# A change to a kernel

A Trainium2 kernel in raw Bass. Each change is traced through the code before it is run; then its result is given, and at the end why.

## The inputs

From the reference program:

~~~python
kernel_name = 'mk_xattn_ffn_d1_seqx_r8_1d90e1'
~~~

The reference program's inputs, by name, type and shape:

~~~text
x: float32 [4, 256, 256]
ctx_512: float32 [4, 256, 64]
mask_SxS2_bk1: bool [256, 256]
mask_BxS2_bf0: bool [4, 256]
L0_xattn_Wq: float32 [64, 64]
L0_xattn_bq: float32 [64]
L0_xattn_Wk: float32 [64, 64]
L0_xattn_bk: float32 [64]
L0_ffn_Wr: float32 [64, 256]
L0_ffn_router_bias: float32 [64]
L0_ffn_affinity: float32 [64, 4]
L0_ffn_te_W1: float32 [128, 256]
L0_ffn_te_b1: float32 [128]
L0_ffn_te_W2: float32 [4, 128]
L0_ffn_te_b2: float32 [4]
L0_ffn_Wg: float32 [64, 256, 64]
L0_ffn_Wu: float32 [64, 256, 64]
L0_ffn_Wd: float32 [64, 64, 256]
L0_ffn_Sg: float32 [2, 256, 256]
L0_ffn_Su: float32 [2, 256, 256]
L0_ffn_Sd: float32 [2, 256, 256]
~~~

## The kernel

This version passes the check below. Parts that the changes do not touch are left out, as marked.

~~~python
from contextlib import ExitStack
import concourse.bass as bass
from concourse import mybir
F32 = mybir.dt.float32
F16 = mybir.dt.float16
BF16 = mybir.dt.bfloat16
I32 = mybir.dt.int32
U32 = mybir.dt.uint32
U8 = mybir.dt.uint8
ALU = mybir.AluOpType
ACT = mybir.ActivationFunctionType
AX = mybir.AxisListType
P = 128
B, S, D = 4, 256, 256
H = 64
E, F, K, ND = 64, 64, 4, 4
NSH, HSH = 2, 256
N = B * S
NT = N // P
TPB = S // P
DC = D // P
HB = P // 2
NP = E // 2
MAXG = 64
MAXOV = MAXG // 2
SLOTS = (NP + MAXOV) * P
WE = DC * 2 * F + D // 2
STEP = N
NJ = NT * K
GJ = 2 * K
BIG = 1e30
SENTINEL = -3e38
CHOSEN = 3e38
ROUND = 12582912.0
EPS = 1e-5
U = 4
XB = 4
YB = 4
WB = 4
NC = 8
EARLY = 2
NR = NJ // GJ
LG_BANK = (4, 6)
HEAD = 1
def build_xattn_moe(nc, x, proj, amask, kmask, router, task, b2, rbias, shared, weights, out):
    z_dram = nc.dram_tensor("z_rows", (N, D), F32, kind="Internal").ap()
    y_dram = nc.dram_tensor("y_slots", (SLOTS, D), I32, kind="Internal").ap()
    with ExitStack() as ctx:
        def sb(name, shape, dt=F32):
            return ctx.enter_context(nc.sbuf_tensor(name, shape, dt))
        def sem(name):
            return ctx.enter_context(nc.semaphore(name))
        w_sb = sb("w_sb", [P, E, WE])
        w_over = sb("w_over", [P, WB, 2, WE])
        shared_sb = sb("shared_sb", [P, NSH * 2 * DC * HSH + NSH * DC * D])
        sgu_sb = shared_sb[:, 0:NSH * 2 * DC * HSH].rearrange("p (i g c h) -> p i g c h", i=NSH, g=2, c=DC)
        sd_sb = shared_sb[:, NSH * 2 * DC * HSH:].rearrange("p (q d) -> p q d", d=D)
        proj_sb = sb("proj_sb", [P, N + 2 * H + 2])
        router_sb = sb("router_sb", [P, DC * E + DC * P + ND + 1])
        wr_sb = router_sb[:, 0:DC * E].rearrange("p (c e) -> p c e", c=DC)
# ... lines 61 to 64 left out
        b2_sb = sb("b2_sb", [B, ND])
        rb_sb = sb("rb_sb", [P, E])
        amask_sb = sb("amask_sb", [P, TPB, S], U8)
        kmask_sb = sb("kmask_sb", [P, B * S], U8)
        xs = sb("xs", [P, NT, D])
        z = sb("z", [P, NT, D])
        zT = sb("zT", [P, DC, N])
        hsh = sb("hsh", [P, NSH * DC, N])
        qc = hsh[:, 0:2, :].rearrange("p a n -> p (a n)").rearrange("p (i d) -> p i d", d=D)
        mb = hsh[:, 2:4, :].rearrange("p a (b s) -> p a b s", b=B)
        qkT = sb("qkT", [P, 2, N])
        sgu_v = qkT[:, :, :].rearrange("p a (r n) -> p a r n", r=2)
        sc = sb("sc", [P, 2, TPB, S])
        kneg = z[:, 0:B, :].rearrange("p b t -> p (b t)")
        aneg = z[:, B:B + TPB, :]
        xg = sb("xg", [P, XB, D])
        xgT = sb("xgT", [P, 2, DC, P])
        sg = sb("sg", [P, 2, F])
        hh = sb("hh", [P, 2, 2, F])
        hT = sb("hT", [P, 2, P])
        ysb = sb("ysb", [P, YB, D])
        tok_now = sb("tok_now", [P, XB], U32)
        ident = sb("ident", [P, P])
# ... lines 88 to 115 left out
        marked = proj_sb[:, NT * (E + 4):2 * NT * (E + 4)].rearrange("p (i e) -> p i e", i=NT)
        top8 = sb("top8", [P, NT, 8])
        chosen = sb("chosen", [P, NT, E], BF16)
        logit = sb("logit", [P, NT, E])
        lmax = sb("lmax", [P, NT])
        slotmap = sb("slotmap", [P, NT, E])
        need = sb("need", [E, 2, P])
        need_bf = sb("need_bf", [E, P], BF16)
        code8 = sb("code8", [P, NT, 8])
        code_i = sb("code_i", [P, 5, NJ], I32)
        slot8 = sb("slot8", [P, NT, 8])
        slot_f = sb("slot_f", [P, 6, NJ])
        slot_i = sb("slot_i", [P, 2, NJ], I32)
        slot_h = sb("slot_h", [P, 2, NJ], F16)
        lane_no = (sc[:, :, :, :].rearrange("p a c s -> p (a c s)").bitcast(F16)
                   .rearrange("p (n l j) -> p n l j", n=NR, j=GJ))
        one_hots = hsh[:, 2, :].bitcast(F16).rearrange("p (w n l j) -> p w n l j", w=2, n=2, j=GJ)
        oh_lane, oh_group = one_hots[:, 0], one_hots[:, 1]
        tok = sb("tok", [P, NP], U32)
        tok_over = sb("tok_over", [P, MAXOV + XB], U32)
        cuml = sb("cuml", [E, 1])
        cmp = sb("cmp", [E, MAXG], BF16)
        group_e = sb("group_e", [1, MAXG + 2 * WB], I32)
        turns_f = sb("turns_f", [1, 1])
        turns = sb("turns", [1, 2], I32)
        pick = sb("pick", [P, NJ])
        junk = z[:, 0, :].rearrange("p (n e) -> p n e", e=E)
        zden = sb("zden", [P, 3, NT])
        wgt = sb("wgt", [P, NJ])
        pairs = [ctx.enter_context(nc.psum_tensor(f"pb{2 * i}", [P, 2, 512], F32)) for i in range(4)]
        pb = [pairs[i // 2][:, i % 2, :] for i in range(8)]
# ... lines 147 to 150 left out
        ld_over = [sem(f"ld_over{n}") for n in range(WB)]
# ... lines 152 to 159 left out
        z_out = sem("z_out")
        zT_ps, zT_sb = sem("zT_ps"), sem("zT_sb")
# ... lines 162 to 171 left out
        unit_ps, unit_sb, unit_h = sem("unit_ps"), sem("unit_sb"), sem("unit_h")
        got = [sem(f"got{n}") for n in range(XB)]
        xT_ps, xT_sb, tok_set, gu_ps, silu_ok, h_ok, hT_ps, hT_sb, y_ps, y_sb = (
            sem("xT_ps"), sem("xT_sb"), sem("tok_set"), sem("gu_ps"), sem("silu_ok"), sem("h_ok"), sem("hT_ps"),
            sem("hT_sb"), sem("y_ps"), sem("y_sb"))
        zeroed = sem("zeroed")
        y_out = [sem(f"y_out{n}") for n in range(YB)]
        back = [sem(f"back{n}") for n in range(NC)]
        pick_ok, w_step = sem("pick_ok"), sem("w_step")
        down_ps, mixed, shared_in, out_ok = sem("down_ps"), sem("mixed"), sem("shared_in"), sem("out_ok")
        def x_rows(dram, b):
            return dram[b * S:(b + 1) * S, :].rearrange("(c p) d -> p c d", p=P)
        def turn_count(eng):
            eng.wait_ge(turns_step, 4)
            return eng.value_load(turns[0:1, 0:1], min_val=HEAD + 1, max_val=MAXOV // U)
        def last_turn_end(eng):
            return eng.value_load(turns[0:1, 1:2], min_val=0, max_val=MAXOV - 2 * U) + 2 * U
        units = [(0, 0, 0), (0, 0, 1), (0, 1, 0), (1, 0, 0), (1, 1, 0), (0, 1, 1), (1, 0, 1), (1, 1, 1)]
        block = ctx.enter_context(nc.Block())
        def over_tiles(eng, step, lags, counts):
            def head(s):
                def which(lag):
                    if s < lag:
                        return None
                    q = s - lag
                    return (True, q, q % U, q - q % U) if q < NP else (False, q - NP, q % U, q - q % U - NP)
                return which
            for s in range(NP + HEAD * U):
                step(head(s), s % U, s - s % U - NP, s)
            n_turns, end = counts()
            with eng.Fori(HEAD, n_turns) as turn:
                for k in range(U):
                    step(lambda lag: (False, turn * U + (k - lag), (k - lag) % U, turn * U + (k - lag - (k - lag) % U)), k, turn * U, None)
            for k in range(lags - 1):
                step(lambda lag: (False, end + (k - lag), (k - lag) % U, end + (k - lag - (k - lag) % U)) if k < lag else None, k, end, None)
            return end
        @block.sync
        def _(sp):
            sp.dma_start(proj_sb[0:H, :], proj).then_inc(ld_proj, 16)
            sp.dma_start(xs[:, 0:TPB, :], x_rows(x, 0)).then_inc(ld_x[0], 16)
            sp.dma_start(kmask_sb[:, :], kmask.partition_broadcast(P)).then_inc(ld_kmask, 16)
            sp.dma_start(amask_sb[:, :, :], amask.rearrange("(c p) t -> p c t", p=P)).then_inc(ld_mask, 16)
            for b in range(1, B):
                sp.dma_start(xs[:, TPB * b:TPB * (b + 1), :], x_rows(x, b)).then_inc(ld_x[b], 16)
            sp.dma_start(router_sb[:, :], router).then_inc(ld_router, 16)
            sp.dma_start(aff_sb[:, :], task).then_inc(ld_task, 16)
            sp.dma_start(b2_sb[:, :], b2.partition_broadcast(B)).then_inc(ld_b2, 16)
            sp.dma_start(rb_sb[:, :], rbias.partition_broadcast(P)).then_inc(ld_rb, 16)
            sp.dma_start(shared_sb[:, :], shared).then_inc(ld_shared, 16)
            def load_weights(n):
                sp.dma_start(w_sb[:, 8 * n:8 * (n + 1), :],
                             weights[8 * n:8 * (n + 1), :, :].rearrange("e p n -> p e n")).then_inc(ld_w[n], 16)
            for n in range(4):
                load_weights(n)
            for b in range(B):
                sp.wait_ge(z_ok, TPB * (b + 1))
                sp.dma_start(x_rows(z_dram, b), z[:, TPB * b:TPB * (b + 1), :]).then_inc(z_out, 16)
                load_weights(4 + b)
            def load_over(group, n):
                _, experts = nc.values_load_multi_w_load_instructions(
                    group_e[0:1, bass.ds(group, 2)], engines=[mybir.EngineType.SP], min_val=0, max_val=E - 1,
                    skip_runtime_bounds_check_because="VectorE has bounded the expert of every group by E - 1")
                for g, e in enumerate(experts):
                    sp.dma_start(w_over[:, n, g, :], weights[bass.ds(e, 1), :, :].rearrange("o p n -> p (o n)")).then_inc(ld_over[n], 16)
            for t in range(NP):
                sp.wait_ge(y_sb, t + 1)
                sp.dma_start(y_dram[t * P:(t + 1) * P, :], ysb[:, t % YB, :].bitcast(I32)).then_inc(y_out[t % YB], 16)
                if t in (16, 19, 22, 25):
                    if t == 16:
                        sp.wait_ge(expert_ok, 2)
                    load_over((t - 16) // 3 * 2, (t - 16) // 3)
            n_turns = turn_count(sp)
            def store(turn, k):
                sp.wait_ge(y_sb, turn * U + (NP + k + 1))
                sp.dma_start(y_dram[bass.ds((turn * U + (NP + k)) * P, P), :],
                             ysb[:, k % YB, :].bitcast(I32)).then_inc(y_out[k % YB], 16)
            with sp.Fori(0, n_turns - 1) as turn:
                for k in range(U):
                    store(turn, k)
                    load_over(turn * (2 * U) + 2 * (k + WB), k % WB)
            for k in range(U):
                store(n_turns - 1, k)
            for i in range(NT):
                sp.wait_ge(mixed, (i + 1) * K)
                sp.wait_ge(shared_in, i + 1)
                sp.dma_start(out[i * P:(i + 1) * P, :], xs[:, i, :]).then_inc(out_ok, 16)
            sp.wait_ge(out_ok, 16 * NT)
        @block.gpsimd
        def _(pool):
            g = nc.gpsimd
            g.memset(mhalf[:, :], -0.5).then_inc(const_ok, 1)
            g.memset(warm[:, :], 0.0).then_inc(warm_ok, 1)
            g.memset(ident[:, :], 0.0).then_inc(const_ok, 1)
            g.memset(ones_bf[:, :], 1.0).then_inc(const_ok, 1)
            g.iota(lanes[:, :, :], [[1, P], [0, GJ]], base=0, channel_multiplier=0, allow_small_or_imprecise_dtypes=True).then_inc(const_ok, 1)
            g.iota(tok_no[:, :], [[P, NT]], base=-N, channel_multiplier=1, allow_small_or_imprecise_dtypes=True).then_inc(const_ok, 1)
            g.iota(e_step[:, :], [[STEP, E]], base=0, channel_multiplier=0, allow_small_or_imprecise_dtypes=True).then_inc(step_ok, 1)
            pool.wait_ge(const_ok, 3)
            g.affine_select(out=ident[:, :], in_=ident[:, :], compare_op=ALU.not_equal, fill=1.0, base=0,
                            pattern=[[-1, P]], channel_multiplier=1).then_inc(const_ok, 1)
            g.affine_select(out=tri[:, :], in_=ones_bf[:, :], compare_op=ALU.is_ge, fill=0.0, base=0,
                            pattern=[[1, P]], channel_multiplier=-1).then_inc(const_ok, 1)
            g.memset(tri_less[:, :], float(HB)).then_inc(const_ok, 1)
            pool.wait_ge(const_ok, 8)
            g.affine_select(out=tri_less[:, :], in_=tri_less[:, :], compare_op=ALU.is_gt, fill=0.0, base=0,
                            pattern=[[1, E]], channel_multiplier=-1).then_inc(const_ok, 1)
            def add_masks(b):
                if b == 0:
                    pool.wait_ge(aneg_ok, 1)
                    pool.wait_ge(mask_ok, 1)
                g.tensor_tensor(mb[:, :, b, :], aneg, kneg[:, b * S:(b + 1) * S].unsqueeze(1).broadcast_to([P, TPB, S]),
                                ALU.add).then_inc(mask_ok, 1)
            for b in range(B):
                t = slice(TPB * b, TPB * (b + 1))
                pool.wait_ge(var1, b + 1)
                g.tensor_tensor(rstd1[:, t], veps[:, 0, t], mhalf[:, t], ALU.pow).then_inc(rstd1_ok, 1)
                if b >= 1:
                    add_masks(b - 1)
            add_masks(B - 1)
            g.iota(expert_keys[:, :, :], [[STEP // HB, E], [0, GJ]], base=0, channel_multiplier=0,
                   allow_small_or_imprecise_dtypes=True).then_inc(step_ok, 1)
            for b in range(B):
                pool.wait_ge(var2, b + 1)
                t = slice(TPB * b, TPB * (b + 1))
                g.tensor_tensor(rstd2[:, t], veps[:, 1, t], mhalf[:, t], ALU.pow).then_inc(rstd2_ok, 1)
            pool.wait_ge(lmax_ok, 1)
            g.tensor_tensor(logit[:, :, :], logit[:, :, :], lmax[:, :].unsqueeze(2).broadcast_to([P, NT, E]),
                            ALU.subtract).then_inc(lsub_ok, 1)
            pool.wait_ge(z_out, 16 * B)
            pool.wait_ge(zeroed, 1)
            pool.wait_ge(tok_step, 3)
            for t in range(NP):
                n = t % XB
                if t >= XB:
                    pool.wait_ge(xT_ps, t - XB + 1)
                g.indirect_dma_start(xg[:, n, :], None, z_dram, bass.IndirectOffsetOnAxis(ap=tok[:, t:t + 1], axis=0),
                                     bounds_check=N - 1, oob_is_err=False).then_inc(got[n], 16)
            tile_no = ctx.enter_context(pool.register("tile_no"))
            pool.reg_mov(tile_no, 1)
            def gather(k):
                pool.wait_ge(tok_set, tile_no)
                pool.reg_add(tile_no, tile_no, 1)
                n = k % XB
                g.indirect_dma_start(xg[:, n, :], None, z_dram, bass.IndirectOffsetOnAxis(ap=tok_now[:, n:n + 1], axis=0),
                                     bounds_check=N - 1, oob_is_err=False).then_inc(got[n], 16)
            for k in range(U):
                pool.wait_ge(xT_ps, NP + k - XB + 1)
                gather(k)
            n_turns = turn_count(pool)
            with pool.Fori(1, n_turns) as _:
                for k in range(U):
                    gather(k)
            for n in range(YB):
                pool.wait_ge(y_out[n], n_turns * (16 * U // YB) + 16 * NP // YB)
            last_row = n_turns * (U * P) + (NP * P - 1)
            pool.wait_ge(slotf, 5)
            for j in range(NJ):
                if j >= NC:
                    pool.wait_ge(mixed, j - NC + 1)
                g.indirect_dma_start(z[:, j % NC, :].bitcast(I32), None, y_dram,
                                     bass.IndirectOffsetOnAxis(ap=slot_i[:, 0, j:j + 1].bitcast(U32), axis=0),
                                     bounds_check=last_row, oob_is_err=False).then_inc(back[j % NC], 16)
        def evac_zT(act, b):
            act.wait_ge(zT_ps, b + 1)
            for c in range(DC):
                nc.scalar.activation(zT[:, c, b * S:(b + 1) * S], pb[b][:, c * S:(c + 1) * S], ACT.Identity,
                                     accum_out=zsum[:, c, b:b + 1]).then_inc(zT_sb, 1)
        @block.scalar
        def _(act):
            a = nc.scalar
            for blk in range(2):
                if blk == 1:
                    act.wait_ge(ld_mask, 16)
                    a.activation(aneg, amask_sb[:, :, :], ACT.Identity, scale=-BIG).then_inc(aneg_ok, 1)
                act.wait_ge(proj_ps, blk + 1)
                for w in range(2):
                    a.activation(qkT[0:H, w, blk * 512:(blk + 1) * 512], pb[blk][w * H:(w + 1) * H, :], ACT.Identity,
                                 bias=proj_sb[0:H, N + 2 * H + w:N + 2 * H + w + 1]).then_inc(qk_sb, 1)
            for i in range(NT):
                act.wait_ge(nmr1_ok, i // TPB + 1)
                a.activation(qc[:, i, :], xs[:, i, :], ACT.Identity, bias=nmr1[:, i:i + 1], scale=rstd1[:, i:i + 1]).then_inc(qc_ok, 1)
            def normalise(b):
                act.wait_ge(nmr2_ok, b + 1)
                for c in range(TPB):
                    i = TPB * b + c
                    a.activation(z[:, i, :], xs[:, i, :], ACT.Identity, bias=nmr2[:, i:i + 1], scale=rstd2[:, i:i + 1]).then_inc(z_ok, 1)
            for b in range(B):
                for c in range(TPB):
                    i = TPB * b + c
                    act.wait_ge(nmax_ok, b + 1)
                    a.activation(sc[:, b % 2, c, :], sc[:, b % 2, c, :], ACT.Exp, bias=nmax[:, i:i + 1],
                                 accum_out=ssum[:, i:i + 1]).then_inc(exp_ok, 1)
                if b >= 1:
                    normalise(b - 1)
                if b >= 2:
                    evac_zT(act, b - 2)
            act.wait_ge(warm_ok, 1)
            a.activation(warm[:, 1:2], warm[:, 0:1], ACT.Gelu)
            normalise(B - 1)
            evac_zT(act, B - 2)
            evac_zT(act, B - 1)
            act.wait_ge(h1_ps, 1)
            a.activation(h1[:, :], pb[5][:, 0:B], ACT.Gelu, bias=b1_sb, scale=1.0 / S).then_inc(h1_ok, 1)
            act.wait_ge(task_dve, 3)
            a.activation(tl[:, 1, :], tl[:, 0, :], ACT.Exp, bias=ts_[:, 1:2], accum_out=ts_[:, 2:3]).then_inc(task_exp, 1)
            for half in range(2):
                act.wait_ge(lb_ok, 2 + half)
                a.activation(logit[:, 4 * half:4 * half + 4, :],
                             pb[LG_BANK[half]][:, 0:4 * E].rearrange("p (i e) -> p i e", e=E), ACT.Identity).then_inc(logit_sb, 1)
            act.wait_ge(lsub_ok, 1)
            a.activation(logit[:, :, :], logit[:, :, :], ACT.Exp).then_inc(lexp_ok, 1)
            def unit(n):
                act.wait_ge(unit_ps, n + 1)
                if n >= 2:
                    act.wait_ge(unit_h, n - 1)
                bank = 2 * (n % 2)
                a.activation(sgu_v[:, 0, n % 2, :], pb[bank][:, :], ACT.Silu).then_inc(unit_sb, 1)
                if n < EARLY:
                    a.activation(sgu_v[:, 1, n % 2, :], pb[bank + 1][:, :], ACT.Identity).then_inc(unit_sb, 1)
            def value(r):
                act.wait_ge(lane_ok, r + 1)
                for c in range(GJ // K):
                    i = r * GJ // K + c
                    a.activation(lane_no[:, r, :, c * K:(c + 1) * K], oh_lane[:, r % 2, :, c * K:(c + 1) * K], ACT.Identity,
                                 scale=tok_no[:, i:i + 1]).then_inc(valued, 1)
            unit(0)
            for r in range(NR):
                value(r)
            for n in range(1, EARLY):
                unit(n)
            def step(which, k, first, s):
                tile = which(3)
                if tile:
                    pair, q, m, r = tile
                    n = m % 2
                    at = q if pair else q + NP
                    act.wait_ge(hT_ps, at + 1)
                    if not pair or q >= 2:
                        act.wait_ge(y_ps, at - 1)
                    a.activation(hT[:, n, :], pb[7][:, 0:P], ACT.Identity).then_inc(hT_sb, 1)
                tile = which(1)
                if tile:
                    pair, q, m, r = tile
                    n = m % 2
                    act.wait_ge(gu_ps, q + 1 if pair else q + (NP + 1))
                    if not pair or q >= 2:
                        act.wait_ge(h_ok, q - 1 if pair else q + (NP - 1))
                    a.activation(sg[:, n, :], pb[2 + n][:, 0:F], ACT.Silu).then_inc(silu_ok, 1)
                tile = which(4)
                if tile:
                    pair, q, m, r = tile
                    n = m % YB
                    act.wait_ge(y_ps, q + 1 if pair else q + (NP + 1))
                    if pair and q >= YB:
                        act.wait_ge(y_out[n], 16 * (q // YB))
                    elif not pair:
                        act.wait_ge(y_out[n], r * (16 // YB) + 16 * NP // YB)
                    a.activation(ysb[:, n, :].rearrange("p (c d) -> p c d", c=2), pairs[2][:, :, 0:P], ACT.Identity).then_inc(y_sb, 1)
            over_tiles(act, step, 5, lambda: (turn_count(act), last_turn_end(act)))
            for n in range(EARLY, len(units)):
                unit(n)
        @block.vector
        def _(dve):
            v = nc.vector
            v.memset(xg[:, :, :], 0.0).then_inc(zeroed, 1)
            v.memset(group_e[:, :], 0).then_inc(expert_ok, 1)
            v.memset(tok_over[:, MAXOV:], 0).then_inc(tok_step, 1)
            def stats(b):
                t = slice(TPB * b, TPB * (b + 1))
                dve.wait_ge(ld_x[b], 16)
                for i in range(TPB * b, TPB * (b + 1)):
                    v.bn_stats(st[:, i, :], xs[:, i, :]).then_inc(stat1, 1)
                for i in range(TPB * b, TPB * (b + 1)):
                    dve.wait_ge(stat1, i + 1)
                    v.bn_aggr(mv1[:, i, :], st[:, i, :]).then_inc(mv1_ok, 1)
                dve.wait_ge(mv1_ok, TPB * (b + 1))
                v.tensor_scalar(veps[:, 0, t], mv1[:, t, 1], EPS, None, ALU.add).then_inc(var1, 1)
            def shift1(b):
                t = slice(TPB * b, TPB * (b + 1))
                dve.wait_ge(rstd1_ok, b + 1)
                v.scalar_tensor_tensor(nmr1[:, t], mv1[:, t, 0], -1.0, rstd1[:, t], ALU.mult, ALU.mult).then_inc(nmr1_ok, 1)
            def scores(b):
# ... lines 454 to 467 left out
                dve.wait_ge(score_m, TPB * (b + 1))
                v.tensor_scalar(nmax[:, t], smax[:, t], -1.0, None, ALU.mult).then_inc(nmax_ok, 1)
            def finish(b):
                t = slice(TPB * b, TPB * (b + 1))
# ... lines 472 to 490 left out
            def shift2(b):
                t = slice(TPB * b, TPB * (b + 1))
                dve.wait_ge(rstd2_ok, b + 1)
                v.scalar_tensor_tensor(nmr2[:, t], mv2[:, t, 0], -1.0, rstd2[:, t], ALU.mult, ALU.mult).then_inc(nmr2_ok, 1)
# ... lines 495 to 566 left out
            def one_hot_lanes(r):
                n, cols = r % 2, slice(r * GJ, (r + 1) * GJ)
                if r >= 2:
                    dve.wait_ge(valued, 2 * (r - 1))
                v.tensor_tensor(oh_lane[:, n, :, :], lanes[:, 0:HB, :],
                                slot_h[:, 0, cols].unsqueeze(1).broadcast_to([P, HB, GJ]), ALU.is_equal).then_inc(lane_ok, 1)
            def one_hot_groups(r, keys, base):
                n, cols = r % 2, slice(r * GJ, (r + 1) * GJ)
                if base + r >= 2:
                    dve.wait_ge(listed, base + r - 1)
                v.tensor_tensor(oh_group[:, n, :, :], keys,
                                slot_h[:, 1, cols].unsqueeze(1).broadcast_to([P, MAXG, GJ]), ALU.is_equal).then_inc(group_ok, 1)
            def tokens(dst, src, rounds):
                dve.wait_ge(listed, rounds)
                for g in range(2):
                    v.tensor_scalar(dst[g * HB:(g + 1) * HB, :], src[:, g::2], float(N), None, ALU.add).then_inc(tok_step, 1)
            def needs():
                dve.wait_ge(count_ps, 1)
                v.tensor_scalar(need[:, 0, :], pb[5][0:E, 0:P], float(HB), 1.0 / HB, ALU.max, ALU.mult).then_inc(need_ok, 1)
                dve.wait_ge(need_ok, 1)
                v.tensor_scalar(need[:, 1, :], need[:, 0, :], -0.5 - 0.5 / HB, ROUND, ALU.add, ALU.add).then_inc(need_ok, 1)
                dve.wait_ge(need_ok, 2)
                v.tensor_scalar(need_bf[:, :], need[:, 1, :], -ROUND, None, ALU.add).then_inc(need_ok, 1)
# ... lines 590 to 617 left out
            def turn_numbers():
                dve.wait_ge(base_ps, 2)
                v.tensor_copy(cuml[:, :], pb[5][0:E, 256:257]).then_inc(cmp_ok, 1)
                v.tensor_scalar(turns_f[:, :], pb[5][0:1, 260:261], 0.5 / U, 0.5 - 0.25 / U, ALU.mult, ALU.add).then_inc(turns_step, 1)
                dve.wait_ge(turns_step, 1)
                v.tensor_scalar(turns_f[:, :], turns_f[:, :], ROUND, -ROUND, ALU.add, ALU.add).then_inc(turns_step, 1)
                dve.wait_ge(turns_step, 2)
                v.tensor_scalar(turns[:, 0:1], turns_f[:, :], float(HEAD + 1), None, ALU.max).then_inc(turns_step, 1)
                dve.wait_ge(turns_step, 3)
                v.tensor_scalar(turns[:, 1:2], turns[:, 0:1], -2.0, float(U), ALU.add, ALU.mult).then_inc(turns_step, 1)
                dve.wait_ge(cmp_ok, 1)
                v.tensor_scalar(cmp[:, :], lanes[0:E, 0:MAXG, 0], cuml[:, :], None, ALU.is_ge).then_inc(cmp_ok, 1)
            def group_experts():
                dve.wait_ge(expert_ps, 1)
                dve.wait_ge(expert_ok, 1)
                v.tensor_scalar(group_e[:, 0:MAXG], pb[6][0:1, 320:320 + MAXG], float(E - 1), None, ALU.min).then_inc(expert_ok, 1)
            codes()
            for r in range(NR):
# ... lines 636 to 641 left out
            def pick_choice(j):
                i, k = j // K, j % K
                if j >= 4:
                    dve.wait_ge(pick_ok, j - 3)
                v.scalar_tensor_tensor(junk[:, j % 4, :], slotmap[:, i, :], slot8[:, i, k:k + 1], logit[:, i, :],
                                       ALU.is_equal, ALU.mult, accum_out=pick[:, j:j + 1]).then_inc(pick_ok, 1)
            def weights_of_choices():
                dve.wait_ge(pick_ok, NJ)
                pk = pick[:, :].rearrange("p (i k) -> p i k", k=K)
                v.tensor_reduce(zden[:, 1, :], pk, AX.X, ALU.add).then_inc(w_step, 1)
                dve.wait_ge(w_step, 2)
                v.scalar_tensor_tensor(zden[:, 2, :], zden[:, 0, :], 1e-8, zden[:, 1, :], ALU.mult, ALU.add).then_inc(w_step, 1)
                dve.wait_ge(w_step, 3)
                v.reciprocal(zden[:, 0, :], zden[:, 2, :]).then_inc(w_step, 1)
                dve.wait_ge(w_step, 4)
                v.tensor_tensor(wgt[:, :].rearrange("p (i k) -> p i k", k=K), pk,
                                zden[:, 0, :].unsqueeze(2).broadcast_to([P, NT, K]), ALU.mult).then_inc(w_step, 1)
            def unit(n):
                i, hc, blk = units[n]
                dve.wait_ge(unit_sb, 2 * n + 2 if n < EARLY else EARLY + n + 1)
                u = sgu_v[:, 1, n % 2, :] if n < EARLY else pb[2 * (n % 2) + 1][:, :]
                v.tensor_tensor(hsh[:, 2 * i + hc, blk * 512:(blk + 1) * 512], sgu_v[:, 0, n % 2, :], u,
                                ALU.mult).then_inc(unit_h, 1)
            for n in range(EARLY):
                unit(n)
            def step(which, k, first, s):
                tile = which(0)
                if tile:
                    pair, q, m, r = tile
                    n = m % 2
                    at = q if pair else q + NP
                    dve.wait_ge(xT_ps, at + 1)
                    if not pair or q >= 2:
                        dve.wait_ge(gu_ps, at - 1)
                    v.tensor_copy(xgT[:, n, :, :], pb[n][:, 0:D].rearrange("p (c n) -> p c n", c=DC)).then_inc(xT_sb, 1)
                    if not pair:
                        v.tensor_copy(tok_now[:, m:m + 1], tok_over[:, bass.ds(q + XB, 1)]).then_inc(tok_set, 1)
                tile = which(1)
                if tile:
                    pair, q, m, r = tile
                    n = m % 2
                    at = q if pair else q + NP
                    dve.wait_ge(silu_ok, at + 1)
                    if not pair or q >= 2:
                        dve.wait_ge(hT_ps, at - 1)
                    v.tensor_tensor(hh[:, n, :, :], sg[:, n, :].unsqueeze(1).broadcast_to([P, 2, F]),
                                    pb[2 + n][:, F:2 * F].unsqueeze(1).broadcast_to([P, 2, F]), ALU.mult).then_inc(h_ok, 1)
                if s is None:
                    return
                if s in (1, 2, 3, 4):
                    one_hot_groups(s - 1, lanes[:, MAXG:2 * MAXG, :], NR)
                if s == 9:
                    dve.wait_ge(lexp_ok, 1)
                    dve.wait_ge(z_out, 16 * B)
                    v.tensor_reduce(zden[:, 0, :], logit[:, :, :], AX.X, ALU.add).then_inc(w_step, 1)
                if s == 8:
                    tokens(tok_over[:, 0:MAXOV], pb[6][0:HB, 192:192 + MAXG], 2 * NR)
                    group_experts()
                    dve.wait_ge(tok_step, 5)
                    for n in range(XB):
                        v.tensor_copy(tok_now[:, n:n + 1], tok_over[:, n:n + 1]).then_inc(tok_set, 1)
                if 13 <= s < 29:
                    pick_choice(2 * (s - 13))
                    pick_choice(2 * (s - 13) + 1)
                if s == 29:
                    weights_of_choices()
            over_tiles(dve, step, 2, lambda: (turn_count(dve), last_turn_end(dve)))
            def add_choice(j):
                i, k = j // K, j % K
                dve.wait_ge(back[j % NC], 16 * (j // NC + 1))
                if k:
                    dve.wait_ge(mixed, j)
                if j == NJ - 1:
                    dve.wait_ge(shared_in, NT)
                v.scalar_tensor_tensor(xs[:, i, :], z[:, j % NC, :], wgt[:, j:j + 1], xs[:, i, :],
                                       ALU.mult, ALU.add).then_inc(mixed, 1)
            def add_shared(i):
                dve.wait_ge(down_ps, i + 1)
                dve.wait_ge(mixed, min(K * (i + 1), NJ - 1))
                v.tensor_tensor(xs[:, i, :], pb[4 + i % 4][:, 0:D], xs[:, i, :], ALU.add).then_inc(shared_in, 1)
# ... lines 722 to 736 left out
        def _(pe):
# ... lines 738 to 750 left out
            def logits(b):
                pe.wait_ge(zT_sb, DC * (b + 1))
                if b == 0:
                    pe.wait_ge(ld_router, 16)
                if b % 2 == 0:
                    pe.wait_ge(score_x, LG_BANK[b // 2] - 3)
                for c in range(TPB):
                    i = TPB * b + c
                    for h in range(DC):
                        t.matmul(pb[LG_BANK[b // 2]][:, i % 4 * E:(i % 4 + 1) * E], zT[:, h, i * P:(i + 1) * P], wr_sb[:, h, :],
                                 start=(i % 4 == 0 and h == 0), stop=False, skip_group_check=True)
            def unit(n, g, halves=(0, 1)):
                i, hc, blk = units[n]
                if n == 0 and g == 0 and 0 in halves:
                    pe.wait_ge(ld_shared, 16)
                if 2 <= n < EARLY + 2:
                    pe.wait_ge(unit_sb, 2 * (n - 1))
                elif n >= EARLY + 2:
                    pe.wait_ge(unit_h, n - 1)
                for h in halves:
                    ins = t.matmul(pb[2 * (n % 2) + g][:, :], sgu_sb[:, i, g, h, hc * P:(hc + 1) * P],
                                   zT[:, h, blk * 512:(blk + 1) * 512], start=(h == 0), stop=(h == DC - 1),
                                   skip_group_check=True)
                if g and 1 in halves:
                    ins.then_inc(unit_ps, 1)
# ... lines 776 to 822 left out
            def list_tokens(r, base, col):
                pe.wait_ge(group_ok, base + r + 1)
                pe.wait_ge(valued, 2 * (r + 1))
                for j in range(GJ):
                    ins = t.matmul(pb[6][0:HB, col:col + MAXG], lane_no[:, r, :, j], oh_group[:, r % 2, :, j],
                                   start=(r == 0 and j == 0), stop=(r == NR - 1 and j == GJ - 1), skip_group_check=True)
                ins.then_inc(listed, 1)
# ... lines 830 to 833 left out
            t.matmul(pb[7][:, :].rearrange("p (i e) -> p i e", e=E), need_bf[:, :],
                     tri_less[:, :].unsqueeze(1).broadcast_to([E, NT, E]),
                     start=False, stop=True, skip_group_check=True).then_inc(base_ps, 1)
            t.matmul(pb[5][0:E, 256:257], tri[0:E, 0:E], need_bf[:, 0:1], start=True, stop=True, skip_group_check=True)
            t.matmul(pb[5][0:1, 260:261], need_bf[:, 0:1], ones_bf[0:E, 0:1], start=True, stop=True,
                     skip_group_check=True).then_inc(base_ps, 1)
            unit(1, 1)
            pe.wait_ge(unit_sb, 2 * EARLY)
            def step(which, k, first, s):
                tile = which(0)
                if tile:
                    pair, q, m, r = tile
                    n = m % 2
                    at = q if pair else q + NP
                    pe.wait_ge(got[m], 16 * (q // XB + 1) if pair else r * (16 // XB) + (NP // XB + 1) * 16)
                    if not pair or q >= 2:
                        pe.wait_ge(xT_sb, at - 1)
                    for h in range(DC):
                        ins = t.transpose(pb[n][:, h * P:(h + 1) * P], xg[:, m, h::DC], ident[:, :])
                    ins.then_inc(xT_ps, 1)
                down = which(4)
                if down:
                    pair, q, m, r = down
                    at = q if pair else q + NP
                    pe.wait_ge(hT_sb, at + 1)
                    if not pair or q >= 1:
                        pe.wait_ge(y_sb, at)
                    if not which(3):
                        t.transpose(pb[7][:, 0:P], hh[:, m % 2, :, :].rearrange("p a f -> p (a f)"), ident[:, :])
                tile = which(3)
                if tile:
                    pair, q, m, r = tile
                    n = m % 2
                    at = q if pair else q + NP
                    pe.wait_ge(h_ok, at + 1)
                    if not pair or q >= 1:
                        pe.wait_ge(hT_sb, at)
                    t.transpose(pb[7][:, 0:P], hh[:, n, :, :].rearrange("p a f -> p (a f)"), ident[:, :]).then_inc(hT_ps, 1)
                tile = which(1)
                if tile:
                    pair, q, m, r = tile
                    n = m % 2
                    at = q if pair else q + NP
                    pe.wait_ge(xT_sb, at + 1)
                    if not pair or q >= 2:
                        pe.wait_ge(h_ok, at - 1)
                    if not pair:
                        pe.wait_ge(ld_over[m], r * (32 // WB) + 32)
                    elif q % 4 == 0:
                        pe.wait_ge(ld_w[q // 4], 16)
                    for c in range(DC):
                        for g in range(2):
                            h = slice(g * HB, (g + 1) * HB)
                            w = w_sb[:, 2 * q + g, :] if pair else w_over[:, m, g, :]
                            ins = t.matmul(pb[2 + n][h, 0:2 * F], xgT[:, n, c, h], w[:, c * 2 * F:(c + 1) * 2 * F],
                                           start=(c == 0), stop=(c == DC - 1))
                    ins.then_inc(gu_ps, 1)
                if down:
                    pair, q, m, r = down
                    n = m % 2
                    for c in range(2):
                        f = slice(c * F, (c + 1) * F)
                        for g in range(2):
                            h = slice(g * HB, (g + 1) * HB)
                            w = w_sb[f, 2 * q + g, :] if pair else w_over[f, m, g, :]
                            ins = t.matmul(pb[4 + c][h, 0:P], hT[f, n, h], w[:, DC * 2 * F:],
                                           start=True, stop=True)
                    ins.then_inc(y_ps, 1)
                if s in (2, 3, 4, 5):
                    list_tokens(s - 2, NR, 192)
                if s == 6:
                    pe.wait_ge(cmp_ok, 2)
                    t.matmul(pb[6][0:1, 320:320 + MAXG], ones_bf[0:E, 0:1], cmp[:, :], start=True, stop=True,
                             skip_group_check=True).then_inc(expert_ps, 1)
            end = over_tiles(pe, step, 5, lambda: (turn_count(pe), last_turn_end(pe)))
            pe.wait_ge(xT_sb, end + NP)
            pe.wait_ge(h_ok, end + NP)
            pe.wait_ge(y_sb, end + NP)
            def shared_out(i):
                if i >= 4:
                    pe.wait_ge(shared_in, i - 3)
                for q in range(NSH * DC):
                    ins = t.matmul(pb[4 + i % 4][:, 0:D], hsh[:, q, i * P:(i + 1) * P], sd_sb[:, q, :],
                                   start=(q == 0), stop=(q == NSH * DC - 1))
                ins.then_inc(down_ps, 1)
            for blk in range(2):
                for n in range(*((EARLY, 5), (5, len(units)))[blk]):
                    unit(n, 0)
                    unit(n, 1)
                pe.wait_ge(unit_h, (5, len(units))[blk])
                for i in range(blk * NT // 2, (blk + 1) * NT // 2):
                    shared_out(i)
def kernel(x, ctx_512, mask_SxS2_bk1, mask_BxS2_bf0, L0_xattn_Wq, L0_xattn_bq, L0_xattn_Wk, L0_xattn_bk,
# ... lines 927 to 931 left out
    def by_feature(w):
        return w.reshape(P, DC, -1)
# ... lines 934 to 953 left out
    aps = {k: nc.dram_tensor(f"in_{k}", v.shape, mybir.dt.from_np(v.dtype), kind="ExternalInput").ap() for k, v in arrays.items()}
    out = nc.dram_tensor("out", (N, D), F32, kind="ExternalOutput").ap()
# ... lines 956 to 959 left out
~~~

## The check

Each version is built for the chip and then run in the instruction-level simulator with its race detector on. The run must end, and the outputs must be finite and agree with the reference within bounds. A version can fail by a data race, a semaphore race, a deadlock, NaN or inf, wrong values, a read of memory that it has not written, or a refusal by the build. The simulator fills memory that was never written with NaN and refuses most reads of bytes that still belong to an earlier tile. The race detector takes semaphore waits and drains, with what follows from them, as order. Queue order serves between TensorE's matmuls and transposes, except in the row-tile case below; on another engine it does not order a compute instruction's write after an earlier compute instruction's read, whatever the distance. It also counts as data races, when nothing orders them, two engines on one PSUM bank and 32-partition quadrant, reads included; two matmuls from different row tiles of one tiling mode into one bank and quadrant; and two Pool instructions in which different Q7 cores both read or both write the same 16 partitions, the cores being counted from each operand's start partition. A wait on an engine's compute instruction covers its earlier compute instructions. Most reads of SBUF or PSUM bytes last written under another tensor's name are refused, padding included.

## Change 1, to the kernel above

~~~diff
--- before.py
+++ after.py
@@ -23,7 +23,7 @@
 NP = E // 2
 MAXG = 64
 MAXOV = MAXG // 2
-SLOTS = (NP + MAXOV) * P
+SLOTS = (NP + MAXOV + 6) * P
 WE = DC * 2 * F + D // 2
 STEP = N
 NJ = NT * K
@@ -33,10 +33,11 @@
 CHOSEN = 3e38
 ROUND = 12582912.0
 EPS = 1e-5
-U = 4
-XB = 4
-YB = 4
-WB = 4
+U = 6
+XB = 6
+YB = 6
+WB = 6
+ZB = 2
 NC = 8
 EARLY = 2
 NR = NJ // GJ
@@ -51,7 +52,7 @@
         def sem(name):
             return ctx.enter_context(nc.semaphore(name))
         w_sb = sb("w_sb", [P, E, WE])
-        w_over = sb("w_over", [P, WB, 2, WE])
+        w_ring = sb("w_ring", [P, WB - ZB - 1, 2, WE])
         shared_sb = sb("shared_sb", [P, NSH * 2 * DC * HSH + NSH * DC * D])
         sgu_sb = shared_sb[:, 0:NSH * 2 * DC * HSH].rearrange("p (i g c h) -> p i g c h", i=NSH, g=2, c=DC)
         sd_sb = shared_sb[:, NSH * 2 * DC * HSH:].rearrange("p (q d) -> p q d", d=D)
@@ -68,10 +69,13 @@
         kmask_sb = sb("kmask_sb", [P, B * S], U8)
         xs = sb("xs", [P, NT, D])
         z = sb("z", [P, NT, D])
+        z_ring = z[:, 1:7, :].rearrange("p i d -> p (i d)").rearrange("p (n g e) -> p n g e", n=ZB, g=2)
         zT = sb("zT", [P, DC, N])
         hsh = sb("hsh", [P, NSH * DC, N])
         qc = hsh[:, 0:2, :].rearrange("p a n -> p (a n)").rearrange("p (i d) -> p i d", d=D)
         mb = hsh[:, 2:4, :].rearrange("p a (b s) -> p a b s", b=B)
+        w_over = ([w_ring[:, n, :, :] for n in range(WB - ZB - 1)] + [z_ring[:, n, :, :] for n in range(ZB)]
+                  + [hsh[:, 3, 0:2 * WE].rearrange("p (g e) -> p g e", g=2)])
         qkT = sb("qkT", [P, 2, N])
         sgu_v = qkT[:, :, :].rearrange("p a (r n) -> p a r n", r=2)
         sc = sb("sc", [P, 2, TPB, S])
@@ -119,7 +123,7 @@
         logit = sb("logit", [P, NT, E])
         lmax = sb("lmax", [P, NT])
         slotmap = sb("slotmap", [P, NT, E])
-        need = sb("need", [E, 2, P])
+        need = kmask_sb[0:E, :].bitcast(F32).rearrange("e (n p) -> e n p", n=2)
         need_bf = sb("need_bf", [E, P], BF16)
         code8 = sb("code8", [P, NT, 8])
         code_i = sb("code_i", [P, 5, NJ], I32)
@@ -132,10 +136,10 @@
         one_hots = hsh[:, 2, :].bitcast(F16).rearrange("p (w n l j) -> p w n l j", w=2, n=2, j=GJ)
         oh_lane, oh_group = one_hots[:, 0], one_hots[:, 1]
         tok = sb("tok", [P, NP], U32)
-        tok_over = sb("tok_over", [P, MAXOV + XB], U32)
+        tok_over = sb("tok_over", [P, MAXOV + 2 * XB], U32)
         cuml = sb("cuml", [E, 1])
         cmp = sb("cmp", [E, MAXG], BF16)
-        group_e = sb("group_e", [1, MAXG + 2 * WB], I32)
+        group_e = sb("group_e", [1, MAXG + 4 * WB], I32)
         turns_f = sb("turns_f", [1, 1])
         turns = sb("turns", [1, 2], I32)
         pick = sb("pick", [P, NJ])
@@ -175,7 +179,7 @@
             sem("xT_ps"), sem("xT_sb"), sem("tok_set"), sem("gu_ps"), sem("silu_ok"), sem("h_ok"), sem("hT_ps"),
             sem("hT_sb"), sem("y_ps"), sem("y_sb"))
         zeroed = sem("zeroed")
-        y_out = [sem(f"y_out{n}") for n in range(YB)]
+        y_out = [sem(f"y_out{n}") for n in range(YB // 2)]
         back = [sem(f"back{n}") for n in range(NC)]
         pick_ok, w_step = sem("pick_ok"), sem("w_step")
         down_ps, mixed, shared_in, out_ok = sem("down_ps"), sem("mixed"), sem("shared_in"), sem("out_ok")
@@ -183,27 +187,29 @@
             return dram[b * S:(b + 1) * S, :].rearrange("(c p) d -> p c d", p=P)
         def turn_count(eng):
             eng.wait_ge(turns_step, 4)
-            return eng.value_load(turns[0:1, 0:1], min_val=HEAD + 1, max_val=MAXOV // U)
+            return eng.value_load(turns[0:1, 0:1], min_val=HEAD + 1, max_val=-(-MAXOV // U))
         def last_turn_end(eng):
-            return eng.value_load(turns[0:1, 1:2], min_val=0, max_val=MAXOV - 2 * U) + 2 * U
+            return eng.value_load(turns[0:1, 1:2], min_val=0, max_val=-(-MAXOV // U) * U - 2 * U) + 2 * U
         units = [(0, 0, 0), (0, 0, 1), (0, 1, 0), (1, 0, 0), (1, 1, 0), (0, 1, 1), (1, 0, 1), (1, 1, 1)]
         block = ctx.enter_context(nc.Block())
+        def pairs_before(n, ring):
+            return len(range(n, NP, ring))
         def over_tiles(eng, step, lags, counts):
             def head(s):
                 def which(lag):
                     if s < lag:
                         return None
                     q = s - lag
-                    return (True, q, q % U, q - q % U) if q < NP else (False, q - NP, q % U, q - q % U - NP)
+                    return (True, q, q % U, q // U) if q < NP else (False, q - NP, (q - NP) % U, (q - NP) // U)
                 return which
             for s in range(NP + HEAD * U):
-                step(head(s), s % U, s - s % U - NP, s)
+                step(head(s), s)
             n_turns, end = counts()
             with eng.Fori(HEAD, n_turns) as turn:
                 for k in range(U):
-                    step(lambda lag: (False, turn * U + (k - lag), (k - lag) % U, turn * U + (k - lag - (k - lag) % U)), k, turn * U, None)
+                    step(lambda lag: (False, turn * U + (k - lag), (k - lag) % U, turn + (k - lag) // U), None)
             for k in range(lags - 1):
-                step(lambda lag: (False, end + (k - lag), (k - lag) % U, end + (k - lag - (k - lag) % U)) if k < lag else None, k, end, None)
+                step(lambda lag: (False, end + (k - lag), (k - lag) % U, n_turns + (k - lag) // U) if k < lag else None, None)
             return end
         @block.sync
         def _(sp):
@@ -227,29 +233,41 @@
                 sp.wait_ge(z_ok, TPB * (b + 1))
                 sp.dma_start(x_rows(z_dram, b), z[:, TPB * b:TPB * (b + 1), :]).then_inc(z_out, 16)
                 load_weights(4 + b)
-            def load_over(group, n):
+            def experts_of(group):
                 _, experts = nc.values_load_multi_w_load_instructions(
-                    group_e[0:1, bass.ds(group, 2)], engines=[mybir.EngineType.SP], min_val=0, max_val=E - 1,
+                    group_e[0:1, bass.ds(group, 4)], engines=[mybir.EngineType.SP], min_val=0, max_val=E - 1,
                     skip_runtime_bounds_check_because="VectorE has bounded the expert of every group by E - 1")
+                return list(experts)
+            def load_over(experts, n):
                 for g, e in enumerate(experts):
-                    sp.dma_start(w_over[:, n, g, :], weights[bass.ds(e, 1), :, :].rearrange("o p n -> p (o n)")).then_inc(ld_over[n], 16)
-            for t in range(NP):
-                sp.wait_ge(y_sb, t + 1)
-                sp.dma_start(y_dram[t * P:(t + 1) * P, :], ysb[:, t % YB, :].bitcast(I32)).then_inc(y_out[t % YB], 16)
-                if t in (16, 19, 22, 25):
-                    if t == 16:
+                    sp.dma_start(w_over[n][:, g, :], weights[bass.ds(e, 1), :, :].rearrange("o p n -> p (o n)")).then_inc(ld_over[n], 16)
+            for t in range(0, NP, 2):
+                n = t % YB
+                sp.wait_ge(y_sb, t + 2)
+                sp.dma_start(y_dram[t * P:(t + 2) * P, :].rearrange("(u p) d -> p u d", p=P),
+                             ysb[:, n:n + 2, :].bitcast(I32)).then_inc(y_out[n // 2], 16)
+                if t in (14, 18, 22):
+                    if t == 14:
                         sp.wait_ge(expert_ok, 2)
-                    load_over((t - 16) // 3 * 2, (t - 16) // 3)
+                        sp.wait_ge(z_out, 16 * B)
+                        sp.wait_ge(zT_ps, B)
+                    first = (t - 14) // 2
+                    experts = experts_of(2 * first)
+                    load_over(experts[:2], first)
+                    load_over(experts[2:], first + 1)
             n_turns = turn_count(sp)
             def store(turn, k):
-                sp.wait_ge(y_sb, turn * U + (NP + k + 1))
-                sp.dma_start(y_dram[bass.ds((turn * U + (NP + k)) * P, P), :],
-                             ysb[:, k % YB, :].bitcast(I32)).then_inc(y_out[k % YB], 16)
+                sp.wait_ge(y_sb, turn * U + (NP + k + 2))
+                sp.dma_start(y_dram[bass.ds((turn * U + (NP + k)) * P, 2 * P), :].rearrange("(u p) d -> p u d", p=P),
+                             ysb[:, k:k + 2, :].bitcast(I32)).then_inc(y_out[k // 2], 16)
             with sp.Fori(0, n_turns - 1) as turn:
-                for k in range(U):
+                for k in range(0, U, 2):
+                    experts = experts_of(turn * (2 * U) + 2 * (k + WB))
+                    sp.wait_ge(y_ps, turn * U + (NP + k + 1))
+                    load_over(experts[:2], k)
                     store(turn, k)
-                    load_over(turn * (2 * U) + 2 * (k + WB), k % WB)
-            for k in range(U):
+                    load_over(experts[2:], k + 1)
+            for k in range(0, U, 2):
                 store(n_turns - 1, k)
             for i in range(NT):
                 sp.wait_ge(mixed, (i + 1) * K)
@@ -315,14 +333,14 @@
                 g.indirect_dma_start(xg[:, n, :], None, z_dram, bass.IndirectOffsetOnAxis(ap=tok_now[:, n:n + 1], axis=0),
                                      bounds_check=N - 1, oob_is_err=False).then_inc(got[n], 16)
             for k in range(U):
-                pool.wait_ge(xT_ps, NP + k - XB + 1)
+                pool.wait_ge(xT_ps, (NP - 1 - k) // XB * XB + k + 1)
                 gather(k)
             n_turns = turn_count(pool)
             with pool.Fori(1, n_turns) as _:
                 for k in range(U):
                     gather(k)
-            for n in range(YB):
-                pool.wait_ge(y_out[n], n_turns * (16 * U // YB) + 16 * NP // YB)
+            for n in range(YB // 2):
+                pool.wait_ge(y_out[n], n_turns * 16 + 16 * pairs_before(2 * n, YB))
             last_row = n_turns * (U * P) + (NP * P - 1)
             pool.wait_ge(slotf, 5)
             for j in range(NJ):
@@ -399,7 +417,7 @@
                 value(r)
             for n in range(1, EARLY):
                 unit(n)
-            def step(which, k, first, s):
+            def step(which, s):
                 tile = which(3)
                 if tile:
                     pair, q, m, r = tile
@@ -423,9 +441,9 @@
                     n = m % YB
                     act.wait_ge(y_ps, q + 1 if pair else q + (NP + 1))
                     if pair and q >= YB:
-                        act.wait_ge(y_out[n], 16 * (q // YB))
+                        act.wait_ge(y_out[n // 2], 16 * (q // YB))
                     elif not pair:
-                        act.wait_ge(y_out[n], r * (16 // YB) + 16 * NP // YB)
+                        act.wait_ge(y_out[n // 2], (r + pairs_before(n // 2 * 2, YB)) * 16)
                     a.activation(ysb[:, n, :].rearrange("p (c d) -> p c d", c=2), pairs[2][:, :, 0:P], ACT.Identity).then_inc(y_sb, 1)
             over_tiles(act, step, 5, lambda: (turn_count(act), last_turn_end(act)))
             for n in range(EARLY, len(units)):
@@ -664,7 +682,7 @@
                                 ALU.mult).then_inc(unit_h, 1)
             for n in range(EARLY):
                 unit(n)
-            def step(which, k, first, s):
+            def step(which, s):
                 tile = which(0)
                 if tile:
                     pair, q, m, r = tile
@@ -839,27 +857,19 @@
                      skip_group_check=True).then_inc(base_ps, 1)
             unit(1, 1)
             pe.wait_ge(unit_sb, 2 * EARLY)
-            def step(which, k, first, s):
+            def step(which, s):
                 tile = which(0)
                 if tile:
                     pair, q, m, r = tile
                     n = m % 2
                     at = q if pair else q + NP
-                    pe.wait_ge(got[m], 16 * (q // XB + 1) if pair else r * (16 // XB) + (NP // XB + 1) * 16)
+                    pe.wait_ge(got[m], 16 * (q // XB + 1) if pair else (r + (pairs_before(m, XB) + 1)) * 16)
                     if not pair or q >= 2:
                         pe.wait_ge(xT_sb, at - 1)
                     for h in range(DC):
                         ins = t.transpose(pb[n][:, h * P:(h + 1) * P], xg[:, m, h::DC], ident[:, :])
                     ins.then_inc(xT_ps, 1)
                 down = which(4)
-                if down:
-                    pair, q, m, r = down
-                    at = q if pair else q + NP
-                    pe.wait_ge(hT_sb, at + 1)
-                    if not pair or q >= 1:
-                        pe.wait_ge(y_sb, at)
-                    if not which(3):
-                        t.transpose(pb[7][:, 0:P], hh[:, m % 2, :, :].rearrange("p a f -> p (a f)"), ident[:, :])
                 tile = which(3)
                 if tile:
                     pair, q, m, r = tile
@@ -874,28 +884,39 @@
                     pair, q, m, r = tile
                     n = m % 2
                     at = q if pair else q + NP
+                    if down and not down[0]:
+                        pe.wait_ge(hT_sb, down[1] + (NP + 1))
+                        pe.wait_ge(y_sb, down[1] + NP)
                     pe.wait_ge(xT_sb, at + 1)
                     if not pair or q >= 2:
                         pe.wait_ge(h_ok, at - 1)
                     if not pair:
-                        pe.wait_ge(ld_over[m], r * (32 // WB) + 32)
+                        pe.wait_ge(ld_over[m], (r + 1) * 32)
                     elif q % 4 == 0:
                         pe.wait_ge(ld_w[q // 4], 16)
                     for c in range(DC):
                         for g in range(2):
                             h = slice(g * HB, (g + 1) * HB)
-                            w = w_sb[:, 2 * q + g, :] if pair else w_over[:, m, g, :]
+                            w = w_sb[:, 2 * q + g, :] if pair else w_over[m][:, g, :]
                             ins = t.matmul(pb[2 + n][h, 0:2 * F], xgT[:, n, c, h], w[:, c * 2 * F:(c + 1) * 2 * F],
                                            start=(c == 0), stop=(c == DC - 1))
                     ins.then_inc(gu_ps, 1)
                 if down:
                     pair, q, m, r = down
                     n = m % 2
+                    if pair:
+                        pe.wait_ge(hT_sb, q + 1)
+                        if q >= 1:
+                            pe.wait_ge(y_sb, q)
+                    elif not which(1):
+                        pe.wait_ge(hT_sb, q + (NP + 1))
+                        pe.wait_ge(y_sb, q + NP)
+                        t.transpose(pb[6][:, 0:P], ident[:, :], ident[:, :])
                     for c in range(2):
                         f = slice(c * F, (c + 1) * F)
                         for g in range(2):
                             h = slice(g * HB, (g + 1) * HB)
-                            w = w_sb[f, 2 * q + g, :] if pair else w_over[f, m, g, :]
+                            w = w_sb[f, 2 * q + g, :] if pair else w_over[m][f, g, :]
                             ins = t.matmul(pb[4 + c][h, 0:P], hT[f, n, h], w[:, DC * 2 * F:],
                                            start=True, stop=True)
                     ins.then_inc(y_ps, 1)
~~~

### Trace

1. The diff, in order.
 - Constants: SLOTS = 70·128, `U`, `XB`, `YB`, `WB` = 6, `ZB` = 2.
 - `w_over` becomes a list: three slots in `w_ring`, two in `z[:, 1:7]`, one in `hsh[:, 3, 0:768]`.
 - `need` becomes a view of `kmask_sb`; `tok_over` grows to 44 columns, `group_e` to 88.
 - `y_out` shrinks to three semaphores. Turn bounds become ceil(32/6) = 6. `which` now gives the turn as `r`.
 - SP: expert reads of four, paired stores, `y_ps` waits before even-slot loads.
 - Pool: new `xT_ps` and `y_out` counts. ACT: new `y_out` counts.
 - PE: new `got` and `ld_over` counts; the down waits move; the filler transpose goes from `pb[7]` to `pb[6]`.

2. Shapes of the borrowed slots. WE = 2·2·64 + 128 = 384. `z[:, 1:7, :]` is 6·256 = 1536 floats = 2·2·384, so `e` is 384. A slot takes 768 floats and the hsh row has 1024. The index `m` or `n` into the list is always a Python integer. All stay under the names z and hsh, so no byte is read under another name.

3. Is z still in use when slots 3 and 4 load? At t = 14 SP waits `z_out` 16·B (the stores that read z) and `zT_ps` B (the transposes). Slots 2 and 3 load at t = 18, slots 4 and 5 at t = 22, after those waits. `junk` is `z[:, 0, :]`, outside rows 1 to 6. At the end Pool gathers into all eight rows, but first waits every `y_out`: store follows y_sb, which follows y_ps, which follows the PE reads. Closed.

4. Is `hsh[:, 3]` free? `one_hots` is row 2. Early units 0 and 1 write row 0. `mb` covers row 3, but it belongs to the attention scores; exp, normalise, z_ok and z_out follow them, and SP has waited z_out. The body of `scores` is left out. Unit 4 writes row 3 only after `unit_sb`, which follows `unit_ps`, which PE issues after all tiles. Closed.

5. `need` in `kmask_sb`: 64 partitions of 1024 bytes, equal to 2·128 floats. All of `need[:, 0, :]` is written before it is read, then `need[:, 1, :]`, with need_ok waits. The mask reader is not printed, but `mask_ok` counts it, Pool waits `mask_ok` before `mb`, and the scores and everything through routing come after. The chain, not queue order, closes the write after read.

6. Turn arithmetic. For G groups: G/12 + 0.5 − 1/24, rounded. G = 12 gives 1.458, hence 1; G = 13 gives 1.54, hence 2; G = 64 gives 5.79, hence 6. At least 2. `turns[1]` = (turns − 2)·6, at most 24, and end = turns·6.
 Bounds: last store row (30 + 32 + 4 + 2)·128 = 68·128, below 70·128. Expert index at turn 5: 60 + 20 + 4 = 84 ≤ 88. `tok_over`: 30 + 5 + 6 = 41 < 44, memset from column 32 on. `last_row` at most 8703. All inside.

7. Ring xg. Pair counts by slot: 6, 6, 5, 5, 5, 5. Overflow tile in slot 2, r = 0: `got[2]` ≥ (0 + 5 + 1)·16 = 96; the five pairs 2, 8, 14, 20, 26 give 80 and the gather 96. Slot 0: 112, correct. Pool before gather k = 0 waits xT_ps 31 (last occupant 30); k = 1: 32; k = 2: 29//6·6 + 3 = 27 (occupant 26). In the loop `tok_set` carries the order, since VectorE sets `tok_now` after xT_ps of the same slot. VectorE sets six at s = 8, so Pool's first six waits, 1 to 6, are met.
 Parity: NP = 32 is even and U is even, so `m % 2` keeps alternating banks across the boundary and the loop's back edge.

8. Ring ysb. Store t has n in {0, 2, 4} and waits y_sb t + 2, so both halves are filled. Pair q = 6 waits y_out[0] ≥ 16. Overflow slot 0, r = 0: 6·16 (stores 0, 6, …, 30); slot 2: 5·16 (last is 26). Pool's final counts are n_turns·16 + 96, 80, 80. Could two stores of one semaphore be in flight at once? No: the next store needs y_sb of tiles that ACT writes only after waiting for the prior store's full count.

9. Weight ring. Turn 0, k = 0: groups 12 to 15 are tiles 6 and 7. SP waits y_ps ≥ 33, which is tile 0's down, so slot 0 is free; `store` waits y_sb ≥ 34, which implies y_ps of tile 1, then slot 1 loads. PE's tile 6 wants `ld_over[0]` ≥ 64. In the loop with k = 0 and lag 1, m = 5 and r = turn − 1, right for the previous turn's tile. The last SP trip, n_turns − 2, loads tiles of the last turn only.

10. Deadlock? Tile q's gate matmul is in step q + 1 and its down in step q + 4. Tile 6 (step 7) needs tile 0's down (step 4). Tile 7 (step 8) needs y_sb of tile 1 (step 5). Tile 11 (step 12) needs y_sb of tile 5 (step 9). ACT's tile 6 output (step 10) needs the store of tiles 0 and 1. No cycle. At t = 14 SP needs expert_ok 2, set at VectorE's s = 8, before y_sb 16.

11. The removed PE block held `hT_sb` at + 1, `y_sb` at and a transpose. For pairs both waits now stand right before the down matmuls. For overflow they stand before the gate matmul, and in the tail (k = 1, 2, 3, where `which(1)` is None) before the filler. Every down path has both. The hT transpose into `pb[7]` keeps its own `hT_sb` wait. In step s the waits need ACT's output of tile s − 5 and hT of tile s − 4, both from ACT's step s − 1, so no cycle.

12. The filler writes `pb[6]`, columns 0 to 127. VectorE's last reads of bank 6 are at s = 8, long covered by the `h_ok` waits. ACT reads banks 4 and 5 at that time. `shared_out` later starts bank 6 with start=True. Down matmuls keep row tile 0 in bank 4 and row tile 64 in bank 5, so no bank has two row tiles of down matmuls.

13. Space per partition: w −3072, xg +2048, ysb +2048, need −1024, tok_over +32, group_e +64, tok_now +8: net about +104 bytes. The total cannot be formed, since lines 88 to 115 are left out; the printed tensors leave few KiB, so a small risk of refusal stays.

14. No fault was found. The riskiest access is the weight load into z rows 1 to 6; `sp.wait_ge(z_out, 16 * B)` with `sp.wait_ge(zT_ps, B)` closes its start, and the Pool's `y_out` waits its end. The forecast is a pass, with a tight SBUF budget as the main doubt.

Verdict before the run: it passes the check (chance of passing: 77 in 100).

### Result

The version passed the check.

## Why change 1 passed

A near version failed with a data race:

~~~text
RaceCondition: Single-core race (core 0)
READ(hh) without proper synchronization with prior op WRITE(hh) which is DVE instruction #345, but this READ is only synchronized with DVE instructions through #344.
Prior Instruction I-2074 : DVE TensorTensor wait:S[hT_ps]>=R[DVE_tmp_2071] out=[dt.float32@hh_set+128:[[256, 128], [1, 128]]] in=[dt.float32@sg_set+64:[[128, 128], [0, 2], [1, 64]], dt.float32@pb2_set+576:[[1024, 128], [0, 2], [1, 64]]] op=AluOpType.mult  update:S[h_ok]++1
[cut]
~~~

From that version to this one:

~~~diff
--- before.py
+++ after.py
@@ -912,5 +912,5 @@
                         pe.wait_ge(hT_sb, q + (NP + 1))
                         pe.wait_ge(y_sb, q + NP)
-                        t.transpose(pb[6][:, 0:P], hh[:, n, :, :].rearrange("p a f -> p (a f)"), ident[:, :])
+                        t.transpose(pb[6][:, 0:P], ident[:, :], ident[:, :])
                     for c in range(2):
                         f = slice(c * F, (c + 1) * F)
~~~

The weakest place is the PE tail, where the filler transpose now runs whenever `which(1)` is empty: k = 1, 2 and 3. It keeps no data, but its operands must still be ordered. The line that holds is `t.transpose(pb[6][:, 0:P], ident[:, :], ident[:, :])`, since VectorE does not rewrite `ident` tile by tile.

The near version read `hh[:, n, :, :]` there, with n from the down tile. At k = 1 that tile is end − 3. `end` is a multiple of 6, so n = 1, the half that VectorE rewrites for tile end − 1. By then PE has waited `h_ok` only through tile end − 2. VectorE's write waits for `silu_ok` of its own tile and `hT_ps` of tile end − 3, neither of which depends on the filler, so nothing orders it against the filler. The message fits: a write at `hh_set+128`, #345, with the reader synchronized through #344. It does not print the reader; the k = 1 filler is likely.

The deciding rule is the message's: a read needs synchronization with the other engine's write. In the kernel before the change, `if not which(3)` limited the tail filler to k = 3, after `h_ok` of tile end − 1 had been waited for at k = 2. The filler's result is never used, so the near race would not alter outputs; a chip was not run.

The trace in hindsight. The forecast was right. Steps 11 and 12 came nearest: the down waits and bank 6 were checked, but the filler's source operand, where the near version broke, was not examined.

Step 6 is false in "Expert index at turn 5: 60 + 20 + 4 = 84": SP's loop ends at turn n_turns − 2, at most 4, so the reads end at 48 + 20 + 4 = 72. Step 12 is false in "VectorE's last reads of bank 6 are at s = 8": `add_shared` reads `pb[4 + i % 4]`, bank 6 at i = 2 and 6.

Steps 4 and 13 rested partly on left-out lines. The pass settles step 13's space doubt and, for the simulator, the borrowed z and hsh slots.

To carry over. When a filler instruction is moved or runs in more steps, check the order of its source reads against the other engine's latest write to that buffer half, even though its result is discarded.
